# A change to a kernel

A Trainium2 kernel in raw Bass for eight cores. Each change is traced through the code before it is run; then its result is given, and at the end why.

## The inputs

From the reference program:

~~~python
kernel_name = 'mk_decoder_preln_d1_seqx_r2_6950f6'
~~~

The reference program's inputs, by name, type and shape, before any split over the cores:

~~~text
x: float32 [16, 100, 512]
ctx_1024: float32 [16, 722, 512]
L0_attn_qkv_w: float32 [1536, 512]
L0_attn_qkv_b: float32 [1536]
L0_attn_out_w: float32 [512, 512]
L0_attn_out_b: float32 [512]
L0_attn_decay_alpha: float32 [16]
L0_xattn_W_qkv: float32 [512, 1536]
L0_xattn_W_proj: float32 [512, 512]
L0_xattn_b_proj: float32 [512]
L0_ffn_router_w: float32 [16, 512]
L0_ffn_router_b: float32 [16]
L0_ffn_expert_w: float32 [16, 512, 512]
~~~

## The kernel

This version passes the check below. Parts that the changes do not touch are left out, as marked.

~~~python
from contextlib import ExitStack
import concourse.bass as bass
from concourse import mybir
F32 = mybir.dt.float32
F16 = mybir.dt.float16
ALU = mybir.AluOpType
ACT = mybir.ActivationFunctionType
AX = mybir.AxisListType
P = 128
NCORES = 8
B, T, D = 16, 100, 512
LB = B // NCORES
NTK = LB * T
S = 722
H, HD = 16, 32
E = 16
KD = D // P
HB = P // HD
NC = -(-S // P)
CS = [min(P, S - c * P) for c in range(NC)]
SH = S // 2
VW = 2 * HD + 1
NU = LB * KD
NSTEP = NU * NC
SROWS = 3 * HD
PADQ = P - T
WS = 64.0
# ... lines 28 to 33 left out
NRAW = 4
ESLOTS = 8
BANKS = 8
WARM_UP = 20
IDLE_PRODUCTS = 5
PIECES = [("qkv", 0, KD), ("qkv", 1, KD), ("qkv", 2, KD), ("ctx0", 0, KD // 2), ("ctx0", 1, KD // 2), ("xqkv", 1, KD),
          ("xqkv", 2, KD), ("wo", 0, KD), ("xqkv", 0, KD), ("ctx1", 0, KD // 2), ("expert", 0, KD), ("ctx1", 1, KD // 2),
          ("wp", 0, KD)]
PIECES += [("expert", e, KD) for e in range(1, E)]
CHUNKS = [(i, kd) for i, (_, _, n) in enumerate(PIECES) for kd in range(n)]
PIECE = {(name, k): i for i, (name, k, _) in enumerate(PIECES)}
def chunks_to(piece):
# ... lines 46 to 58 stand in the diff
    ("M4", 1, [("K", 5, 0)]),
    ((0, 0), 2, [("K", 5, 1), ("V", 1, 0), ("K", 6, 0), ("K", 6, 1), ("K", 7, 0), ("K", 7, 1)]),
    ((2, 0), 3, [("V", 1, 1), ("V", 1, 2), ("V", 1, 3), ("V", 1, 4), ("V", 1, 5)]), ((4, 3), KD, [("X", 0)]),
    (TURN_AT, 1, [("T", 0)]), (ROUTE_AT, 1, [("R", 0)]), ((6, 1), 2, [("E", 0), ("E", 1), ("E", 2)]),
    ((7, 1), 1, [("G", 0), ("I", 0)]), ((7, 3), 2, [("E", 3)]),
]
FILL_AT = {}
for _point, _units in (
        ("F1", [("K", 0, 0), ("K", 0, 1)]), ("F2", [("K", 1, 0)]), ("F3", [("K", 1, 1)]), ("F4", [("V", 0, 0)]),
        ("F5", [("V", 0, 1)]), ("F6", [("V", 0, 2)]), ("F7", [("V", 0, 3)]), ("F8", [("V", 0, 4), ("K", 2, 0)]),
        ("F9", [("K", 2, 1)]), ("F10", [("K", 3, 0), ("K", 3, 1), ("V", 0, 5)])):
    FILL_AT[_point] = [(unit, 0, 1) for unit in _units]
for _first, _parts, _units in DEALT:
    _i = POINTS.index(_first)
    for _k, _unit in enumerate(_units):
# ... lines 74 to 81 stand in the diff
    for _unit, _part, _parts in _units:
        if _part == _parts - 1:
            _at = (POINTS + ["tail1"])[POINTS.index(_point) + 1] if _point in POINTS else _point
            EVACUATE_AT.setdefault(_at, []).append(_unit)
FILL = [unit for units in FILL_AT.values() for unit, part, _ in units if part == 0]
FILL_NO = {unit: i for i, unit in enumerate(FILL)}
TURNED = [u for u in FILL if u[0] in "KVT"]
LATER = [u for u in FILL if u[0] != "E"]
SPLIT_AT, SPLIT_LO_AT = {}, {}
# ... lines 91 to 107 stand in the diff
        stack.enter_context(nc.sbuf_tensor("slab", [P, room], mybir.dt.uint8))
        cursor = [base]
        def at(name, shape, dt):
            n = mybir.dt.size(dt)
            for s in shape[1:]:
                n *= s
            t = nc.alloc_sbuf_tensor_at(name, shape, dt, offset=cursor[0])
            cursor[0] += -(-n // 32) * 32
            assert cursor[0] <= base + room, (name, cursor[0] - base - room)
            return t
        def pair(name, shape):
            return at(name + "_hi", shape, F16), at(name + "_lo", shape, F16)
        def ring(name, n, shape, dt):
            return [at(f"{name}{i}", shape, dt) for i in range(n)]
        def sem(name):
            return stack.enter_context(nc.semaphore(name))
        ident = at("ident", [P, P], F32)
        rows_place = cursor[0]
        rows = at("rows", [T, 3 * D + E], F32)
        vb_row, ob_row, pb_row = (rows[:, i * D:(i + 1) * D] for i in range(3))
        rb_row = rows[:, 3 * D:3 * D + E]
        decay_row = at("decay_row", [T, H], F32)
        qkb_col = at("qkb_col", [P, 2 * KD], F32)
        X = at("X", [T, LB, D], F32)
        xn = ring("xn", LB, [T, D], F32)
# ... lines 133 to 136 left out
        router_raw = at("router_raw", [P, KD, E], F32)
        rT_hi, rT_lo = pair("rT", [P, KD, E])
        eps_col = at("eps_col", [P, 1], F32)
        stats, mv = at("stats", [T, LB, 6], F32), at("mv", [T, LB, 2], F32)
        log_var, rstd, shift = (at(n, [T, LB], F32) for n in ("log_var", "rstd", "shift"))
        softplus = at("softplus", [T, 3, H], F32)
        sm_max, sm_sum = ring("sm_max", LB, [T, H], F32), ring("sm_sum", LB, [T, H], F32)
        negm = at("negm", [T, LB * H], F16)
        ident16 = at("ident16", [T, T], F16)
        att2 = ring("att2", 2, [T, HB, HD], F32)
        av_hi, av_lo = at("av_hi", [T, HB, HD], F32), at("av_lo", [T, HB, HD], F32)
        rden = at("rden", [T, HB], F32)
        lg, rep = (at(n, [T, LB, E + 2], F32) for n in ("lg", "rep"))
# ... lines 150 to 156 stand in the diff
        end, cursor[0] = cursor[0], rows_place
        ew_hi = at("ew0_hi", [P, KD, D], F16)
        assert cursor[0] <= rows_place + 2 * D * 4
        cursor[0] = end
        ew[0] = ew_hi, at("ew0_lo", [P, KD, D], F16)
        first = cursor[0]
        wqkv_hi, wqkv_lo = pair("wqkv", [P, 3, KD, D])
# ... lines 164 to 167 left out
        gateB = at("gateB", [P, E, NTK], F32)
# ... lines 169 to 171 left out
        plain = ring("plain", 2, [P, KD, T], F32)
# ... lines 173 to 175 left out
        for i, old in enumerate(("wx0", "ctx0", "wx1", "VA0", "wx2")):
# ... lines 177 to 179 left out
            if old == "VA0":
                plain += [at(f"plain{k}", [P, KD, T], F32) for k in (2, 3)]
# ... lines 182 to 184 left out
            elif old == "VA0":
                VA[0] = at("VA0", [P, NC, H, VW], F16)
# ... lines 187 to 201 left out
        QS = at("QS", [SROWS + 1, HB, KD, NTK], F16)
# ... lines 203 to 212 left out
        probs = ring("probs", LB, [T, KD, HB * T], F32)
        pT = ring("pT", LB, [T, KD, HB * T], F32)
        decay_bias = at("decay_bias", [T, KD, HB * T], F32)
        V1 = ring("V1", LB, [T, D], F32)
        neg_dist = at("neg_dist", [T, T], F32)
        cursor[0] = max(cursor[0], end)
        psum = stack.enter_context(nc.psum_tensor("psum", [P, BANKS, 512], F32))
        x_ld, ident_ld, rows_ld, qkb_ld, dist_ld, router_ld = (
            sem(f"{n}_ld") for n in ("x", "ident", "rows", "qkb", "dist", "router"))
        decay_ld = sem("decay_ld")
        first_ld = sem("first_ld")
        raw_ld = [sem(f"raw_ld{i}") for i in range(NRAW)]
        split_hi, split_lo, split_lo_pool, router_split = (
            sem(n) for n in ("split_hi", "split_lo", "split_lo_pool", "router_split"))
        zeros_set, eps_set, kbd_set, pad_set, ident_set = (
            sem(f"{n}_set") for n in ("zeros", "eps", "kbd", "pad", "ident"))
        sp_dve, sp_act, decay_set = sem("sp_dve"), sem("sp_act"), sem("decay_set")
        class Norm:
            def __init__(self, n):
                self.bn, self.var, self.log, self.rec, self.shift, self.xn, self.tr, self.hi, self.lo, self.bias = (
                    sem(f"ln{n}_{s}") for s in ("bn", "var", "log", "rec", "shift", "xn", "tr", "hi", "lo", "bias"))
        ln1, ln2, ln3 = Norm(1), Norm(2), Norm(3)
        ln1_xn1, k_ev, k_ev2 = sem("ln1_xn1"), sem("k_ev"), sem("k_ev2")
        qk_mm, qk_ev, v_mm, v_ev = sem("qk_mm"), sem("qk_ev"), sem("v_mm"), sem("v_ev")
        s1_mm, s1_t, s1_max, s1_exp, s1_rec, s1_nrm = (
            sem(f"s1_{n}") for n in ("mm", "t", "max", "exp", "rec", "nrm"))
        pT_tr, pT_ev, o1_mm, o1_hi, o1_lo = sem("pT_tr"), sem("pT_ev"), sem("o1_mm"), sem("o1_hi"), sem("o1_lo")
        out_mm, res1, q_mm, q_hi, q_lo = sem("out_mm"), sem("res1"), sem("q_mm"), sem("q_hi"), sem("q_lo")
        fill_mm, fill_hi, fill_free, plain_ev = sem("fill_mm"), sem("fill_hi"), sem("fill_free"), sem("plain_ev")
        ones_ld, qs_ld = sem("ones_ld"), [sem(f"qs_ld{i}") for i in range(2)]
        ks_ld = [sem(f"ks_ld{u}") for u in range(NU)]
        max_mm, max_rd, max_tr, max_ev = sem("max_mm"), sem("max_rd"), sem("max_tr"), sem("max_ev")
# ... lines 245 to 251 stand in the diff
        TOP_STEPS = 16
        def need(eng, s, v):
            if v > 0:
                eng.wait_ge(s, v)
        def filled(eng, unit):
            if unit[0] == "E":
                eng.wait_ge(plain_ev, unit[1] + 1)
            else:
                eng.wait_ge(fill_free, LATER.index(unit) + 1)
# ... lines 261 to 268 left out
        def expert_read(eng, e):
            if e < NH:
                eng.wait_ge(half_mm, e + 1)
            else:
                eng.wait_ge(e_mm, e - NH + 1)
        def add_no(e, b=None):
            return b * NH + e if e < NH else (LB - 1) * NH + e
# ... lines 276 to 299 left out
        def split_place_free(eng, piece):
            name, k, _ = PIECES[piece]
# ... lines 302 to 316 left out
            elif name == "expert":
                last = {2: [("K", KD - 1, 1), ("V", 0, NC - 1)], 3: [("K", NU - 1, 1)], 5: [("V", LB - 1, NC - 1)],
                        6: [("K", NU - 1, 1), ("V", LB - 1, NC - 1)]}[k]
                eng.wait_ge(fill_mm, max(FILL_NO[unit] for unit in last) + 1)
# ... lines 321 to 326 left out
        def bank(i, n=P, cols=512):
            return psum[0:n, i, 0:cols]
        def blocks(i, n=P, k=KD, width=P):
            return psum[0:n, i, 0:k * width].rearrange("p (k w) -> p k w", w=width)
        def tokens(b):
            return slice(b * T, b * T + T)
# ... lines 333 to 343 left out
        def _(sp):
            def load(piece):
# ... lines 346 to 353 left out
                sp.dma_start(raw_of(piece), src).then_inc(raw_ld[piece % NRAW], 16)
            sp.dma_start(X[:], x_in).then_inc(x_ld, 16)
            first, halves = raw_of(0), (slice(0, KD // 2), slice(KD // 2, KD))
            sp.dma_start(first[:, halves[0], :], qkv_w[0][:, halves[0], :]).then_inc(first_ld, 16)
            sp.dma_start(ident[:], ident_in).then_inc(ident_ld, 16)
            sp.dma_start(first[:, halves[1], :], qkv_w[0][:, halves[1], :]).then_inc(raw_ld[0], 16)
            sp.dma_start(decay_row[:], decay).then_inc(decay_ld, 16)
            sp.dma_start(neg_dist[:], dist_in).then_inc(dist_ld, 16)
            load(1)
            sp.dma_start(qkb_col[:], qk_bias).then_inc(qkb_ld, 16)
            load(2)
            sp.dma_start(rows[:], row_bias).then_inc(rows_ld, 16)
            sp.dma_start(router_raw[:], router_w).then_inc(router_ld, 16)
            for piece in range(3, PIECE["wp", 0] + 1):
                load(piece)
            def stack_queries(i):
                f = (slice(0, 1), slice(1, KD))[i]
                sp.wait_ge(q_lo, f.stop)
                for r, part in enumerate((qx_hi, qx_lo, qx_hi)):
                    sp.dma_start(QS[HD * r:HD * r + HD, :, f, :], part[:, f, :]).then_inc(qs_ld[i], 16)
            def stack_keys(u):
                filled(sp, ("K", u, 1))
                if u >= 4:
                    sp.wait_ge(st_mm, (u - 3) * NC)
                for r, part in enumerate((k_hi, k_hi, k_lo)):
                    sp.dma_start(KS[u // 2 % 2][HD * r:HD * r + HD, :, u % 2:u % 2 + 1, :],
                                 part[:, u % 4:u % 4 + 1, :]).then_inc(ks_ld[u], 16)
            sp.wait_ge(o1_mm, LB)
            for p in range(2):
                sp.dma_start(KS[p][SROWS:SROWS + 1, :, :, :], ones_in).then_inc(ones_ld, 16)
            stack_keys(0)
            stack_keys(1)
            stack_queries(0)
            stack_queries(1)
            stack_keys(2)
            stack_keys(3)
            nxt = [PIECE["expert", 1]]
            def load_next():
# ... lines 392 to 413 stand in the diff
                sp.wait_ge(e_add, add_no(E - 1) + 1 + half)
                ks = slice(half * KD // 2, (half + 1) * KD // 2)
                sp.dma_start(y_out[:, ks, :], acc[:, ks, :]).then_inc(y_st, 16)
            sp.wait_ge(y_st, 32)
        @block.gpsimd
        def _(pool):
# ... lines 420 to 424 left out
            for h in range(H):
                pool.tensor_scalar(decay_bias[:, h // HB, (h % HB) * T:(h % HB + 1) * T], neg_dist[:],
                                   softplus[:, 0, h:h + 1], None, ALU.mult).then_inc(decay_set, 1)
            def add_bias(st, b, bias):
                normalisation(pool, st, b)
                pool.tensor_tensor(X[:, b, :], X[:, b, :], bias, ALU.add).then_inc(st.bias, 1)
            def scale_probs(m):
# ... lines 432 to 435 left out
                pool.tensor_tensor(pr, pr, sm_sum[b][:, heads].unsqueeze(2).to_broadcast([T, H // 2, T]),
                                   ALU.mult).then_inc(s1_nrm, 1)
            def split(chunk):
# ... lines 439 to 445 left out
                pool.tensor_tensor(lo[:, kd, :], raw_of(piece)[:, kd, :], hi[:, kd, :],
                                   ALU.subtract).then_inc(split_lo_pool, 1)
# ... lines 448 to 457 left out
            for k in range(2):
                for chunk in chunks_of(PIECE["ctx1", k]):
# ... lines 460 to 471 left out
            for n in range(NSTEP):
# ... lines 473 to 475 left out
                pool.tensor_tensor(P_lo[r][0:m, 0:HB * T], P32[n % len(P32)][0:m, :], P_hi[r][0:m, 0:HB * T],
                                   ALU.subtract).then_inc(p_los, 1)
                if c == PV_LAG and u > 0:
                    add_parts(u - 1)
                for chunk in SPLIT_AT.get((u, c), []):
                    split(chunk)
                if (u, c) == (NU - 1, NC - 1):
                    add_parts(NU - 1)
            def add_expert(i, cols):
                need(pool, e_add, i)
# ... lines 486 to 492 stand in the diff
                t = plain[e % len(plain)][:]
                g = gateB[:, e, tokens(0)].unsqueeze(1).to_broadcast([P, KD, T])
                pool.tensor_tensor(t, t, g, ALU.mult).then_inc(plain_mul, 1)
                pool.wait_ge(plain_mul, e + 1)
                need(pool, e_add, e)
                pool.tensor_tensor(acc[:, :, tokens(0)], acc[:, :, tokens(0)], t, ALU.add).then_inc(e_add, 1)
            for e in range(NH):
                filled(pool, ("I", 1))
                pool.wait_ge(half_mul, e + 1)
                add_expert(add_no(e, 1), tokens(1))
            for e in FULL[:-1]:
                pool.wait_ge(e_mul, e - NH + 1)
                add_expert(add_no(e), slice(0, NTK))
        @block.scalar
        def _(act):
            def split(chunk):
# ... lines 509 to 511 left out
                elif kd == 0 or chunk == KD // 2:
                    act.wait_ge(raw_ld[piece % NRAW], 16 * (piece // NRAW + 1))
                if kd == 0:
                    split_place_free(act, piece)
                last = act.activation(split_of(piece)[0][:, kd, :], raw_of(piece)[:, kd, :], ACT.Copy,
                                      scale=weight_scale(piece))
                last.then_inc(split_hi, 1)
            def split_piece(name, k=0):
                for chunk in chunks_of(PIECE[name, k]):
                    split(chunk)
            def split_half(name, k, half):
                for chunk in chunks_of(PIECE[name, k])[half * KD // 2:(half + 1) * KD // 2]:
                    split(chunk)
            def inverse_std(st, b):
# ... lines 526 to 528 left out
                act.activation(rstd[:, b:b + 1], log_var[:, b:b + 1], ACT.Exp, scale=-0.5).then_inc(st.rec, 1)
            def normalised(st, b):
                act.wait_ge(st.shift, b + 1)
                act.activation(xn[b][:], X[:, b, :], ACT.Identity, bias=shift[:, b:b + 1],
                               scale=rstd[:, b:b + 1]).then_inc(st.xn, 1)
            def turned_hi(st, b, bk):
                act.wait_ge(st.tr, b + 1)
                act.activation(nT_hi[:, :, tokens(b)], blocks(bk, width=T), ACT.Copy).then_inc(st.hi, 1)
# ... lines 537 to 552 left out
            def qk_out(i):
                act.wait_ge(qk_mm, i + 1)
                src = psum[:, 4 + i % 4, 0:NTK]
                if i < KD:
                    act.activation(qT[:, i, :], src, ACT.Identity, bias=qkb_col[:, i:i + 1],
                                   scale=1.0 / WS).then_inc(qk_ev, 1)
                    return
                for j in range(HB // 2):
                    r = slice(HD * j, HD * j + HD)
                    last = act.activation(kbd[r, i - KD, :, j, :], src[r, :].rearrange("p (b t) -> p b t", b=LB),
                                          ACT.Identity, bias=qkb_col[r, i:i + 1], scale=1.0 / WS)
                last.then_inc(k_ev, 1)
# ... lines 565 to 577 left out
            def exponentials(m):
                b, hf = m // 2, m % 2
                act.wait_ge(s1_max, m + 1)
                for h in range(hf * H // 2, (hf + 1) * H // 2):
                    pr = probs[b][:, h // HB, (h % HB) * T:(h % HB + 1) * T]
                    last = act.activation(pr, pr, ACT.Exp, bias=sm_max[b][:, h:h + 1], accum_out=sm_sum[b][:, h:h + 1])
                last.then_inc(s1_exp, 1)
            def turned_probs(m):
                b, hf = m // 2, m % 2
                for f2 in range(2):
                    act.wait_ge(pT_tr, 2 * m + f2 + 1)
                    act.activation(pT[b][:, 2 * hf + f2, :], bank(turn_bank(m, f2), T, HB * T),
                                   ACT.Copy).then_inc(pT_ev, 1)
            def attended_hi(b):
                act.wait_ge(o1_mm, b + 1)
                act.activation(attT_hi[:, :, tokens(b)], blocks(ATTEND_BANK + b, width=T), ACT.Copy).then_inc(o1_hi, 1)
            def evacuate(point):
                for unit in EVACUATE_AT.get(point, []):
# ... lines 596 to 599 left out
                    if unit[0] == "E":
# ... lines 601 to 603 left out
                        act.activation(plain[e % len(plain)][:], blocks(bk, width=T), ACT.Copy).then_inc(plain_ev, 1)
                        continue
                    if unit[0] == "K":
                        _, u, hf = unit
                        if u >= 4:
                            act.wait_ge(ks_ld[u - 4], 16 * STACK_DMAS)
                        act.activation(k_hi[:, u % 4, SH * hf:SH * hf + SH], bank(bk, P, SH), ACT.Copy,
                                       scale=1.0 / WS).then_inc(fill_hi, 1)
                    elif unit[0] == "V":
                        _, b, c = unit
                        if c == 0:
                            act.wait_ge(pad_set, 1 if b == 0 else 2)
                        act.activation(VA[b][0:CS[c], c, :, 0:HD], blocks(bk, CS[c], H, HD), ACT.Copy,
                                       scale=1.0 / WS).then_inc(fill_hi, 1)
                    else:
                        act.activation(nT_hi[:, :, tokens(unit[1])], blocks(bk, width=T), ACT.Copy).then_inc(fill_hi, 1)
# ... lines 620 to 651 left out
            for f in range(KD):
                act.wait_ge(q_mm, f + 1)
                act.activation(qx_hi[:, f, :], bank(Q_BANKS[f], P, NTK), ACT.Copy, scale=1.0 / WS).then_inc(q_hi, 1)
# ... lines 655 to 658 left out
            act.activation(ident16[:], ident[0:T, 0:T], ACT.Copy).then_inc(ident_set, 1)
            def max_out(u):
                b, f = u // KD, u % KD
                act.wait_ge(max_tr, u + 1)
                act.activation(QS[SROWS:SROWS + 1, :, f, tokens(b)],
                               psum[SROWS:SROWS + 1, 2, 0:HB * T].rearrange("o (j t) -> o j t", j=HB),
                               ACT.Copy).then_inc(max_ev, 1)
            def attended_again_hi(u):
                b, f = u // KD, u % KD
                act.wait_ge(at_tr, u + 1)
                act.activation(attT_hi[:, f, tokens(b)], psum[:, 6 + u % 2, 300:300 + T], ACT.Copy).then_inc(at_hi, 1)
# ... lines 670 to 675 left out
            for n in range(NSTEP):
# ... lines 677 to 682 left out
                act.activation(P_hi[r][0:m, 0:HB * T], bank(4 + n % 2, m, HB * T), ACT.Exp, scale=SCALE)
                need(act, p_los, n - len(P32) + 1)
                act.activation(P32[n % len(P32)][0:m, :], bank(4 + n % 2, m, HB * T), ACT.Exp, scale=SCALE).then_inc(p_exp, 1)
# ... lines 686 to 688 left out
                for chunk in SPLIT_AT.get((u, c), []):
# ... lines 690 to 693 left out
                    normalised(ln3, 0)
                if (u, c) == after(ROUTE_AT, 2):
                    gate_exp(0)
            attended_again_hi(NU - 1)
            evacuate("tail1")
            inverse_std(ln3, 1)
            normalised(ln3, 1)
# ... lines 701 to 707 stand in the diff
            def split(chunk):
                piece, kd = CHUNKS[chunk]
                if chunk in ON_POOL:
                    return
                if first_of_engine(chunk):
                    split_place_free(dve, piece)
                dve.wait_ge(split_hi, chunk + 1)
                hi, lo = split_of(piece)
                dve.scalar_tensor_tensor(out=lo[:, kd, :], in0=raw_of(piece)[:, kd, :], scalar=weight_scale(piece),
                                         in1=hi[:, kd, :], op0=ALU.mult, op1=ALU.subtract).then_inc(split_lo, 1)
            def split_piece(name, k=0):
                for chunk in chunks_of(PIECE[name, k]):
                    split(chunk)
            def split_half(name, k, half):
                for chunk in chunks_of(PIECE[name, k])[half * KD // 2:(half + 1) * KD // 2]:
                    split(chunk)
            def statistics(st, b):
                dve.bn_stats(stats[:, b, :], X[:, b, :]).then_inc(st.bn, 1)
                dve.wait_ge(st.bn, b + 1)
                dve.bn_aggr(mv[:, b, :], stats[:, b, :]).then_inc(st.var, 1)
            def scale_shift(st, b):
                dve.wait_ge(st.rec, b + 1)
                dve.scalar_tensor_tensor(out=shift[:, b:b + 1], in0=mv[:, b, 0:1], scalar=-1.0, in1=rstd[:, b:b + 1],
                                         op0=ALU.mult, op1=ALU.mult).then_inc(st.shift, 1)
            def turned_lo(st, b, bk):
                dve.wait_ge(st.hi, b + 1)
                dve.scalar_tensor_tensor(out=nT_lo[:, :, tokens(b)], in0=blocks(bk, width=T), scalar=1.0,
                                         in1=nT_hi[:, :, tokens(b)], op0=ALU.mult, op1=ALU.subtract).then_inc(st.lo, 1)
# ... lines 736 to 741 left out
            dve.tensor_scalar(xn[1][:], X[:, 1, :], mv[:, 1, 0:1], rstd[:, 1:2], ALU.subtract, ALU.mult).then_inc(ln1_xn1, 1)
# ... lines 743 to 761 left out
            def keys_out(i):
                dve.wait_ge(qk_mm, i + 1)
                for j in range(HB // 2, HB):
                    r = slice(HD * j, HD * j + HD)
                    last = dve.tensor_scalar(kbd[r, i - KD, :, j, :],
                                             psum[r, 4 + i % 4, 0:NTK].rearrange("p (b t) -> p b t", b=LB), 1.0 / WS,
                                             qkb_col[r, i:i + 1], ALU.mult, ALU.add)
                last.then_inc(k_ev2, 1)
            def v_out(b):
                dve.wait_ge(v_mm, b + 1)
                dve.scalar_tensor_tensor(out=V1[b][:], in0=bank(b, T), scalar=1.0 / WS, in1=vb_row, op0=ALU.mult,
# ... lines 773 to 777 left out
            def logits(m):
# ... lines 779 to 781 left out
                dve.scalar_tensor_tensor(out=probs[b][:, f, :], in0=psum[0:T, bk:bk + 2, 0:HB * T], scalar=SCALE,
                                         in1=decay_bias[:, f, :], op0=ALU.mult, op1=ALU.add).then_inc(s1_t, 1)
                dve.wait_ge(s1_t, m + 1)
                dve.tensor_reduce(sm_max[b][:, half(hf)], by_head(b)[:, half(hf), :], AX.X, ALU.max,
# ... lines 786 to 789 left out
                dve.reciprocal(sm_sum[b][:, half(hf)], sm_sum[b][:, half(hf)]).then_inc(s1_rec, 1)
            def attended_lo(b):
                dve.wait_ge(o1_hi, b + 1)
                dve.scalar_tensor_tensor(out=attT_lo[:, :, tokens(b)], in0=blocks(ATTEND_BANK + b, width=T), scalar=1.0,
                                         in1=attT_hi[:, :, tokens(b)], op0=ALU.mult, op1=ALU.subtract).then_inc(o1_lo, 1)
            def residual(b, src, bias, done):
                dve.wait_ge(bias, b + 1)
# ... lines 797 to 805 stand in the diff
                t = tmp[i % 2][:, :, 0:n]
                if len(src.shape) == 4:
                    t = t.rearrange("p (k f) t -> p k f t", f=src.shape[2])
                    g = gateB[:, e, cols].unsqueeze(1).unsqueeze(1).to_broadcast([P, src.shape[1], src.shape[2], n])
                else:
                    g = gateB[:, e, cols].unsqueeze(1).to_broadcast([P, KD, n])
                return dve.tensor_tensor(t, src, g, ALU.mult)
            def evacuate(point):
                for unit in EVACUATE_AT.get(point, []):
                    i, bk, kind = FILL_NO[unit], fill_bank(unit), unit[0]
                    if kind == "E":
                        continue
                    if kind in "KVT":
# ... lines 819 to 821 left out
                    if kind == "K":
                        _, u, hf = unit
# ... lines 824 to 826 left out
                        last = dve.scalar_tensor_tensor(out=k_lo[:, u % 4, cols], in0=bank(bk, P, SH), scalar=1.0 / WS,
                                                        in1=k_hi[:, u % 4, cols], op0=ALU.mult, op1=ALU.subtract)
                    elif kind == "V":
                        _, b, c = unit
                        va = VA[b][0:CS[c], c, :, :]
                        last = dve.scalar_tensor_tensor(out=va[:, :, HD + 1:VW], in0=blocks(bk, CS[c], H, HD),
                                                        scalar=1.0 / WS, in1=va[:, :, 0:HD], op0=ALU.mult,
                                                        op1=ALU.subtract)
                    elif kind == "T":
                        cols = tokens(unit[1])
                        last = dve.scalar_tensor_tensor(out=nT_lo[:, :, cols], in0=blocks(bk, width=T), scalar=1.0,
                                                        in1=nT_hi[:, :, cols], op0=ALU.mult, op1=ALU.subtract)
                    elif kind == "X":
                        b = unit[1]
                        dve.wait_ge(ln2.bias, b + 1)
                        last = dve.scalar_tensor_tensor(out=X[:, b, :], in0=bank(bk, T), scalar=1.0 / WS,
                                                        in1=X[:, b, :], op0=ALU.mult, op1=ALU.add)
                    elif kind == "R":
                        b = unit[1]
# ... lines 846 to 852 stand in the diff
                    last.then_inc(fill_free, 1)
                    if kind == "X":
                        filled(dve, unit)
                        statistics(ln3, unit[1])
            keys_out(4)
            keys_out(5)
            keys_out(6)
# ... lines 860 to 866 left out
            split_piece("xqkv", 1)
# ... lines 868 to 872 left out
            split_piece("xqkv", 2)
# ... lines 874 to 879 left out
            split_piece("wo")
            evacuate("F5")
            dve.wait_ge(router_ld, 16)
            dve.tensor_scalar(rT_hi[:], router_raw[:], WS, None, ALU.mult).then_inc(router_split, 1)
            dve.wait_ge(router_split, 1)
            dve.scalar_tensor_tensor(out=rT_lo[:], in0=router_raw[:], scalar=WS, in1=rT_hi[:], op0=ALU.mult,
                                     op1=ALU.subtract).then_inc(router_split, 1)
# ... lines 887 to 904 left out
            for f in range(KD):
                dve.wait_ge(q_hi, f + 1)
                dve.scalar_tensor_tensor(out=qx_lo[:, f, :], in0=bank(Q_BANKS[f], P, NTK), scalar=1.0 / WS,
                                         in1=qx_hi[:, f, :], op0=ALU.mult, op1=ALU.subtract).then_inc(q_lo, 1)
# ... lines 909 to 916 left out
            def normalise(u):
# ... lines 918 to 922 left out
                scale = rden[:].unsqueeze(2).to_broadcast([T, HB, HD])
                dve.tensor_tensor(av_hi[:], pv[:, :, 0:HD], scale, ALU.mult).then_inc(nrm, 1)
                dve.tensor_tensor(av_lo[:], pv[:, :, HD + 1:VW], scale, ALU.mult).then_inc(nrm, 1)
            def attended_again_lo(u):
                b, f = u // KD, u % KD
                dve.wait_ge(at_hi, u + 1)
                dve.scalar_tensor_tensor(out=attT_lo[:, f, tokens(b)], in0=psum[:, 6 + u % 2, 300:300 + T], scalar=1.0,
                                         in1=attT_hi[:, f, tokens(b)], op0=ALU.mult, op1=ALU.subtract).then_inc(at_lo, 1)
# ... lines 931 to 961 left out
            def residual_with_router(b):
                dve.tensor_scalar(gsum[:, b, 5:6], gsum[:, b, 4:5], EPS, None, ALU.mult).then_inc(x2e_set, 1)
                dve.wait_ge(x2e_set, 2 * b + 1)
                dve.tensor_scalar(x2e[b][:], X[:, b, :], gsum[:, b, 5:6], None, ALU.add).then_inc(x2e_set, 1)
# ... lines 966 to 969 left out
            for n in range(NSTEP):
# ... lines 971 to 979 left out
                for chunk in SPLIT_LO_AT.get((u, c), []):
# ... lines 981 to 991 left out
            normalise(NU - 1)
            attended_again_lo(NU - 1)
            evacuate("tail2")
            scale_shift(ln3, 1)
            evacuate("tail4")
            evacuate("tail5")
# ... lines 998 to 1008 stand in the diff
                split_piece("expert", e)
            for e in FULL:
                if e + 6 < E:
                    split_piece("expert", e + 6)
                bk = EBANKS[(e - NH) % 4]
                if e < E - 1:
                    dve.wait_ge(e_mm, e - NH + 1)
                    src = psum[:, bk:bk + 2, 0:2 * NTK].rearrange("p k (f t) -> p k f t", f=2)
# ... lines 1017 to 1022 stand in the diff
                need(dve, e_add, i - 1)
                t = tmp[i % 2][:, ks, :]
                src = psum[:, EBANKS[(len(FULL) - 1) % 4] + half, 0:2 * NTK].rearrange("p (f t) -> p f t", f=2)
                dve.tensor_tensor(t, src, g, ALU.mult).then_inc(e_mul, 1)
                dve.wait_ge(e_mul, len(FULL) + half)
                dve.wait_ge(e_add, i)
                dve.tensor_tensor(acc[:, ks, :], acc[:, ks, :], t, ALU.add).then_inc(e_add, 1)
        @block.tensor
        def _(pe):
            def product(dst, stationary, moving, arrive=None, part=0, parts=1):
                n = 0
                for kd in range(KD):
                    if arrive is not None and n * parts // (3 * KD) == part:
                        arrive(kd)
                    for a, b in split3(*stationary(kd), *moving(kd)):
                        if n * parts // (3 * KD) == part:
                            mm = pe.matmul(dst, a, b, start=(n == 0), stop=(n == 3 * KD - 1), skip_group_check=parts > 1)
                        n += 1
                return mm
            def transposes(dst, src):
                for kd in range(KD):
                    last = pe.transpose(dst[:, kd, 0:T], src[0:T, kd * P:kd * P + P], ident[0:T, 0:T])
                return last
# ... lines 1046 to 1048 left out
            def arriving(name, k=0):
                return lambda kd: is_split(pe, PIECE[name, k], kd)
            def keep_warm(bk, operand, n):
                for _ in range(n):
                    pe.matmul(bank(bk, P, 2 * NTK), operand[:, 0, 0:P], operand[:, 0:2, 0:NTK], start=True, stop=True)
# ... lines 1054 to 1069 left out
            def scores(m):
                b, hf = m // 2, m % 2
                for f2 in range(2):
                    f = 2 * hf + f2
                    mm = pe.matmul(bank(score_bank(m, f2), T, HB * T), qT[:, f, tokens(b)],
                                   kbd[:, f, b, :, :].rearrange("p j t -> p (j t)"), start=True, stop=True)
                mm.then_inc(s1_mm, 1)
# ... lines 1077 to 1086 left out
            def attend(b):
                pe.wait_ge(pT_ev, 4 * b + 4)
                pe.wait_ge(v_ev, b + 1)
                for f in range(KD):
                    for j in range(HB):
                        h = f * HB + j
                        mm = pe.matmul(psum[HD * j:HD * j + HD, ATTEND_BANK + b, f * T:f * T + T],
                                       V1[b][:, h * HD:h * HD + HD], pT[b][:, f, j * T:j * T + T], start=True, stop=True)
                mm.then_inc(o1_mm, 1)
# ... lines 1096 to 1101 left out
            def expert(e, dst, cols, half_done=None, part=0, parts=1):
                hi, lo = ew[e % ESLOTS]
                mm = None
                for nb in range(KD):
# ... lines 1106 to 1108 left out
                    mm = product(dst(nb), lambda kd: (hi[:, kd, n], lo[:, kd, n]),
                                 lambda kd: (nT_hi[:, kd, cols], nT_lo[:, kd, cols]))
                    if half_done is not None and nb == KD // 2 - 1:
                        mm.then_inc(half_done, 1)
                return mm
            def fill(point):
                for unit, part, parts in FILL_AT.get(point, []):
                    i, bk, kind = FILL_NO[unit], fill_bank(unit), unit[0]
                    if i >= 2:
                        filled(pe, FILL[i - 2])
                    if kind == "K":
                        _, u, hf = unit
# ... lines 1121 to 1124 left out
                        mm = product(bank(bk, P, SH), lambda kd: (wx[1][0][:, kd, f], wx[1][1][:, kd, f]),
                                     lambda kd: (ctx_hi[b][:, kd, cols], ctx_lo[b][:, kd, cols]), None, part, parts)
                    elif kind == "V":
                        _, b, c = unit
# ... lines 1129 to 1131 left out
                        mm = product(bank(bk, CS[c]), lambda kd: (ctx_hi[b][:, kd, cols], ctx_lo[b][:, kd, cols]),
                                     lambda kd: (wx[2][0][:, kd, :], wx[2][1][:, kd, :]), None, part, parts)
                    elif kind == "X":
                        b = unit[1]
                        is_split(pe, PIECE["wp", 0])
                        mm = product(bank(bk, T), lambda kd: (attT_hi[:, kd, tokens(b)], attT_lo[:, kd, tokens(b)]),
                                     lambda kd: (wop_hi[:, kd, :], wop_lo[:, kd, :]),
                                     lambda kd: pe.wait_ge(at_lo, b * KD + kd + 1), part, parts)
                    elif kind == "T":
                        pe.wait_ge(ln3.xn, unit[1] + 1)
                        mm = transposes(blocks(bk, width=T), xn[unit[1]])
                    elif kind == "R":
# ... lines 1144 to 1146 left out
                        mm = product(bank(bk, T, E), lambda kd: (nT_hi[:, kd, tokens(b)], nT_lo[:, kd, tokens(b)]),
                                     lambda kd: (rT_hi[:, kd, :], rT_lo[:, kd, :]))
                    elif kind == "G":
                        b = unit[1]
                        pe.wait_ge(top_dve, (b + 1) * TOP_STEPS)
                        mm = pe.transpose(bank(bk, E, T), gate[:, b, :], ident[0:T, 0:T])
                    elif kind == "I":
                        pe.wait_ge(x2e_set, 2 * unit[1] + 2)
                        mm = transposes(blocks(bk, width=T), x2e[unit[1]])
                    else:
# ... lines 1157 to 1159 left out
                        mm = expert(e, lambda nb: psum[:, bk, nb * T:nb * T + T], tokens(0), None, part, parts)
                    if part == parts - 1:
                        mm.then_inc(fill_mm, 1)
# ... lines 1163 to 1202 left out
            def scores_for_max(h):
# ... lines 1204 to 1211 left out
                for i in range(2):
                    mm = pe.matmul(bank(max_bank(h) + i, T, SH), QS[0:SROWS, j, f, tokens(b)],
                                   KS[u // 2 % 2][0:SROWS, j, u % 2, SH * i:SH * i + SH], start=True, stop=True)
                mm.then_inc(max_mm, 1)
            def turn_max(u):
# ... lines 1217 to 1219 left out
                for j in range(HB):
                    mm = pe.matmul(psum[SROWS:SROWS + 1, 2, j * T:j * T + T], negm[:, u * HB + j:u * HB + j + 1],
                                   ident16[:], start=True, stop=True)
                mm.then_inc(max_tr, 1)
            def weighted_values(n):
# ... lines 1225 to 1234 left out
                for j in range(HB):
# ... lines 1236 to 1238 left out
                    mm = pe.matmul(psum[:, 6 + u % 2, o:o + HD + 1], P_lo[r][0:m, q], VA[b][0:m, c, h, 0:HD + 1],
                                   start=False, stop=(c == NC - 1), skip_group_check=True)
                mm.then_inc(pv_mm, 1)
# ... lines 1242 to 1245 left out
            def warm_until(unit, n):
                filled(pe, FILL[FILL_NO[unit] - 2])
                keep_warm(fill_bank(unit), wop_hi, n)
# ... lines 1249 to 1256 left out
            for n in range(NSTEP):
# ... lines 1258 to 1262 left out
                for j in range(HB):
                    mm = pe.matmul(psum[0:m, 4 + n % 2, j * T:j * T + T],
                                   KS[u // 2 % 2][:, j, u % 2, c * P:c * P + m], QS[:, j, f, tokens(b)],
                                   start=True, stop=True)
                mm.then_inc(st_mm, 1)
# ... lines 1268 to 1273 left out
                fill((u, c))
                if (u, c) in IDLE_AT:
                    warm_until(IDLE_AT[u, c], IDLE_PRODUCTS)
                if c == HB - 1 and u + 1 < NU:
                    turn_max(u + 1)
            for n in range(NSTEP - PV_LAG, NSTEP):
                weighted_values(n)
# ... lines 1281 to 1295 stand in the diff
                expert(e, lambda nb: psum[:, bk, nb * T:nb * T + T], tokens(1)).then_inc(half_mm, 1)
            for i, e in enumerate(FULL):
                bk = EBANKS[i % 4]
                if i >= 4:
                    pe.wait_ge(e_mul, i - 3)
                elif bk == 0:
                    pe.wait_ge(fill_free, len(LATER))
                    pe.wait_ge(plain_ev, NH)
                else:
                    pe.wait_ge(half_mul, max(k + 1 for k, bank in enumerate(HALF_BANKS) if bank in (bk, bk + 1)))
                is_split(pe, PIECE["expert", e])
                expert(e, lambda nb: psum[:, bk + nb // 2, nb % 2 * NTK:nb % 2 * NTK + NTK], slice(0, NTK),
                       e_mm if e == E - 1 else None).then_inc(e_mm, 1)
def kernel(x, ctx_1024, L0_attn_qkv_w, L0_attn_qkv_b, L0_attn_out_w, L0_attn_out_b, L0_attn_decay_alpha,
           L0_xattn_W_qkv, L0_xattn_W_proj, L0_xattn_b_proj, L0_ffn_router_w, L0_ffn_router_b, L0_ffn_expert_w):
    import numpy as np
    import concourse.bacc as bacc
    from concourse.bass_utils import run_bass_kernel_spmd
# ... lines 1314 to 1324 left out
    tokens = np.arange(T, dtype=np.float32)
    shared = {
# ... lines 1327 to 1331 left out
        "expert_w": whole(np.asarray(L0_ffn_expert_w).reshape(E, KD, P, D).transpose(0, 2, 1, 3)),
# ... lines 1333 to 1351 left out
~~~

## The check

Each version is built for the chip and then run in the instruction-level simulator with its race detector on. The run must end, and the outputs must be finite and agree with the reference within bounds. A version can fail by a data race, a semaphore race, a deadlock, NaN or inf, wrong values, a read of memory that it has not written, or a refusal by the build. The simulator fills memory that was never written with NaN and refuses most reads of bytes that still belong to an earlier tile.

## Change 1, to the kernel above

~~~diff
--- before.py
+++ after.py
@@ -46,13 +46,13 @@
     return sum(n for _, _, n in PIECES[:piece + 1])
 def chunks_of(piece):
     return range(chunks_to(piece) - PIECES[piece][2], chunks_to(piece))
-NH = 7
+NH = 8
 STEPS = [(u, c) for u in range(NU) for c in range(NC)]
 STD_AT, NORM_AT, TURN_AT, ROUTE_AT = (5, 2), (5, 3), (5, 4), (6, 0)
 def after(step, n):
     return STEPS[STEPS.index(step) + n]
 IDLE_AT = {(5, 1): ("T", 0), (5, 2): ("T", 0), (5, 3): ("T", 0), (5, 5): ("R", 0)}
-IDLE_TAIL = {"tail4": (("T", 1), 10), "tail6": (("G", 1), 8)}
+GATE_SCALE = 4096.0
 POINTS = [f"M{j}" for j in range(HB + 1)] + STEPS
 DEALT = [
     ("M0", 2, [("K", 4, 0), ("K", 4, 1)]),
@@ -74,8 +74,8 @@
         for _part in range(_parts):
             FILL_AT.setdefault(POINTS[_i + _k * _parts + _part], []).append((_unit, _part, _parts))
 for _point, _units in (
-        ("tail1", [("E", 4)]), ("tail2", [("X", 1)]), ("tail3", [("E", 5)]), ("tail4", [("T", 1), ("E", 6)]),
-        ("tail5", [("R", 1)]), ("tail6", [("G", 1), ("I", 1)])):
+        ("tail1", [("E", 4)]), ("tail2", [("X", 1)]), ("tail3", [("E", 5), ("E", 6)]), ("tail4", [("T", 1), ("E", 7)]),
+        ("tail5", [("R", 1)]), ("tail6", [("I", 1)])):
     FILL_AT[_point] = [(unit, 0, 1) for unit in _units]
 EVACUATE_AT = {}
 for _point, _units in FILL_AT.items():
@@ -91,17 +91,18 @@
 ON_POOL = {i for i, (piece, _) in enumerate(CHUNKS) if PIECES[piece][0].startswith("ctx")}
 for _unit, _piece in ((e, PIECE["expert", e]) for e in range(1, NH)):
     _hi = {4: (2, 3, 4, 5), 5: (1, 4, 5, 5)}.get(_unit, (1, 2, 3, 5))
-    _lo = {4: ((4, 4), (4, 5), (5, 4), (5, 4)), 5: ((5, 4), (6, 4), (6, 5), (6, 5)),
-           6: ((7, 1), (7, 2), (7, 4), (7, 5))}.get(_unit, ((_unit, 2), (_unit, 4), (_unit, 4), (_unit + 1, 1)))
+    _lo = {4: ((4, 4), (4, 4), (4, 5), (5, 2)), 5: ((5, 4), (5, 5), (6, 1), (6, 2)), 6: ((6, 4), (6, 5), (6, 5), (7, 1)),
+           7: ((7, 2), (7, 4), (7, 4), (7, 5))}.get(_unit, ((_unit, 2), (_unit, 4), (_unit, 4), (_unit + 1, 1)))
     for _c, _point, _chunk in zip(_hi, _lo, chunks_of(_piece)):
         SPLIT_AT.setdefault((_unit, _c), []).append(_chunk)
         SPLIT_LO_AT.setdefault(_point, []).append(_chunk)
-HALF_BANKS = (2, 3, 4, 5, 6, 7, 2)
+HALF_BANKS = (2, 3, 4, 7, 6, 5, 2, 3)
 FULL = list(range(NH, E))
-EBANKS = (0, 4, 6, 2)
+EBANKS = (0, 6, 4, 2)
+GATE_GROUPS = ((7, 0, range(0, 5)), (6, 0, range(5, 10)), (5, 0, range(10, 15)), (3, KD * T, range(15, E)))
 def decoder_layer(nc, x_in, ctx_in, qkv_w, out_w, xqkv_w, xproj_w, router_w, expert_w, qk_bias, row_bias, decay,
                   ident_in, dist_in, ones_in, y_out):
-    gate_dram = nc.dram_tensor("gate_scratch", [LB, E, T], F32, kind="Internal").ap()
+    gate_dram = nc.dram_tensor("gate_scratch", [E, T], F32, kind="Internal").ap()
     with ExitStack() as stack:
         base = -(-nc.sbuf_base // 64) * 64
         room = nc.sbuf_usable_end - base - 128
@@ -150,7 +151,8 @@
         top8 = at("top8", [T, LB, 8], F32)
         mask, ex, gate = (at(n, [T, LB, E], F32) for n in ("mask", "ex", "gate"))
         gsum = at("gsum", [T, LB, 8], F32)
-        gateT = ring("gateT", LB, [E, T], F32)
+        gateT = at("gateT", [E, T], F32)
+        gate_hi, gate_lo = (at(n, [T, E], F16) for n in ("gate_hi", "gate_lo"))
         raw = ring("raw", NRAW, [P, KD * D], F32)
         wop_hi, wop_lo = pair("wop", [P, KD, D])
         ew = [None] * ESLOTS
@@ -245,7 +247,8 @@
         st_mm, p_exp, p_los, pv_mm = sem("st_mm"), sem("p_exp"), sem("p_los"), sem("pv_mm")
         nrm, att_rd, at_tr, at_hi, at_lo = sem("nrm"), sem("att_rd"), sem("at_tr"), sem("at_hi"), sem("at_lo")
         lg_set, top_dve, lg_exp, x2e_set = (sem(n) for n in ("lg_set", "top_dve", "lg_exp", "x2e_set"))
-        gate_out, gate_ld = sem("gate_out"), [[sem(f"gate_ld{b}_{part}") for part in range(2)] for b in range(LB)]
+        gate_out, gate_ld = sem("gate_out"), [sem(f"gate_ld{part}") for part in range(2)]
+        gate_split, gate_mm, gate_ev = sem("gate_split"), sem("gate_mm"), sem("gate_ev")
         half_mm, half_mul, plain_mul = sem("half_mm"), sem("half_mul"), sem("plain_mul")
         e_mm, e_mul, e_add, y_st = sem("e_mm"), sem("e_mul"), sem("e_add"), sem("y_st")
         STACK_DMAS = 3
@@ -392,22 +395,18 @@
                 if nxt[0] < len(PIECES):
                     load(nxt[0])
                     nxt[0] += 1
-            def send_gates(b):
-                filled(sp, ("G", b))
-                sp.dma_start(gate_dram[b], gateT[b][:]).then_inc(gate_out, 16)
-                sp.wait_ge(gate_out, 16 * (b + 1))
+            def send_gates():
+                filled(sp, ("G", 0))
+                sp.dma_start(gate_dram[:], gateT[:]).then_inc(gate_out, 16)
+                sp.wait_ge(gate_out, 16)
                 for part in range(2):
                     es = slice(part * NH, NH if part == 0 else E)
-                    sp.dma_start(gateB[:, es, tokens(b)],
-                                 gate_dram[b][es, :].partition_broadcast(P)).then_inc(gate_ld[b][part], 16)
+                    sp.dma_start(gateB[:, es, tokens(0)], gate_dram[es, :].partition_broadcast(P)).then_inc(gate_ld[part], 16)
             for u in range(NU - 1):
                 load_next()
                 if u + 4 < NU:
                     stack_keys(u + 4)
-            send_gates(0)
-            while nxt[0] <= PIECE["expert", NH - 1 + NRAW]:
-                load_next()
-            send_gates(1)
+            send_gates()
             while nxt[0] < len(PIECES):
                 load_next()
             for half in range(2):
@@ -486,7 +485,7 @@
                 a = acc[:, :, cols]
                 t = tmp[i % 2][:, :, 0:cols.stop - cols.start]
                 pool.tensor_tensor(a, a, t, ALU.add).then_inc(e_add, 1)
-            pool.wait_ge(gate_ld[0][0], 16)
+            pool.wait_ge(gate_ld[0], 16)
             filled(pool, ("I", 0))
             for e in range(NH):
                 filled(pool, ("E", e))
@@ -701,7 +700,15 @@
             evacuate("tail3")
             evacuate("tail4")
             gate_exp(1)
-            for e in range(NH, E):
+            def gates_out():
+                for k, (bk, o, es) in enumerate(GATE_GROUPS):
+                    act.wait_ge(gate_mm, k + 1)
+                    act.activation(gateB[:, es.start:es.stop, tokens(1)],
+                                   psum[:, bk, o:o + len(es) * T].rearrange("p (e t) -> p e t", t=T), ACT.Copy,
+                                   scale=1.0 / GATE_SCALE).then_inc(gate_ev, 1)
+            split_piece("expert", NH)
+            gates_out()
+            for e in range(NH + 1, E):
                 split_piece("expert", e)
         @block.vector
         def _(dve):
@@ -797,9 +804,14 @@
                 dve.scalar_tensor_tensor(out=X[:, b, :], in0=src, scalar=1.0 / WS, in1=X[:, b, :], op0=ALU.mult,
                                          op1=ALU.add).then_inc(done, 1)
                 dve.wait_ge(done, b + 1)
+            def gates_spread(b, e):
+                if b == 0:
+                    dve.wait_ge(gate_ld[0 if e < NH else 1], 16)
+                else:
+                    dve.wait_ge(gate_ev, next(k for k, (_, _, es) in enumerate(GATE_GROUPS) if e in es) + 1)
             def multiply(i, e, src, cols):
                 for b in range(cols.start // T, cols.stop // T):
-                    dve.wait_ge(gate_ld[b][0 if e < NH else 1], 16)
+                    gates_spread(b, e)
                 keys_stacked(dve)
                 need(dve, e_add, i - 1)
                 n = cols.stop - cols.start
@@ -846,7 +858,7 @@
                         last = dve.scalar_tensor_tensor(out=lg[:, b, 0:E], in0=bank(bk, T, E), scalar=1.0 / WS,
                                                         in1=rb_row, op0=ALU.mult, op1=ALU.add)
                     elif kind == "G":
-                        last = dve.tensor_copy(gateT[unit[1]][:], bank(bk, E, T))
+                        last = dve.tensor_copy(gateT[:], bank(bk, E, T))
                     else:
                         keys_stacked(dve)
                         last = dve.tensor_copy(acc[:, :, tokens(unit[1])], blocks(bk, width=T))
@@ -998,11 +1010,16 @@
             largest_logits(1)
             router_softmax(1)
             gates(1)
+            dve.tensor_scalar(gate_hi[:], gate[:, 1, :], GATE_SCALE, None, ALU.mult).then_inc(gate_split, 1)
+            dve.wait_ge(gate_split, 1)
+            dve.scalar_tensor_tensor(out=gate_lo[:], in0=gate[:, 1, :], scalar=GATE_SCALE, in1=gate_hi[:], op0=ALU.mult,
+                                     op1=ALU.subtract).then_inc(gate_split, 1)
             residual_with_router(1)
+            split_piece("expert", NH)
             evacuate("tail6")
-            for e in range(NH, NH + 3):
-                split_piece("expert", e)
             for e in range(NH):
+                if e in (3, 5):
+                    split_piece("expert", NH + e // 2)
                 dve.wait_ge(half_mm, e + 1)
                 multiply(add_no(e, 1), e, blocks(HALF_BANKS[e], width=T), tokens(1)).then_inc(half_mul, 1)
             for e in range(NH + 3, NH + 6):
@@ -1017,6 +1034,8 @@
                     multiply(add_no(e), e, src, slice(0, NTK)).then_inc(e_mul, 1)
             for half in range(2):
                 dve.wait_ge(e_mm, len(FULL) + half)
+                for b in range(LB):
+                    gates_spread(b, E - 1)
                 g = gateB[:, E - 1, :].unsqueeze(1).to_broadcast([P, 2, NTK])
                 ks = slice(2 * half, 2 * half + 2)
                 i = add_no(E - 1)
@@ -1281,15 +1300,24 @@
             fill("tail1")
             turn_attended(NU - 1)
             for i in range(2, 6):
-                if f"tail{i}" in IDLE_TAIL:
-                    warm_until(*IDLE_TAIL[f"tail{i}"])
                 fill(f"tail{i}")
+            def spread_gates():
+                pe.wait_ge(gate_split, 2)
+                for bk, o, es in GATE_GROUPS:
+                    for j, e in enumerate(es):
+                        for i, part in enumerate((gate_hi, gate_lo)):
+                            mm = pe.matmul(psum[:, bk, o + j * T:o + j * T + T], part[:, e:e + 1].to_broadcast([T, P]),
+                                           ident16[:], start=(i == 0), stop=(i == 1))
+                    mm.then_inc(gate_mm, 1)
             pe.wait_ge(at_lo, NU)
             for e in range(NH):
-                if e == 2:
-                    warm_until(*IDLE_TAIL["tail6"])
+                bk = HALF_BANKS[e]
+                if e == 3:
+                    spread_gates()
                     fill("tail6")
-                bk = HALF_BANKS[e]
+                for k, (gate_bank, _, _) in enumerate(GATE_GROUPS):
+                    if e >= 3 and gate_bank == bk:
+                        pe.wait_ge(gate_ev, k + 1)
                 if bk in HALF_BANKS[:e]:
                     pe.wait_ge(half_mul, HALF_BANKS.index(bk) + 1)
                 is_split(pe, PIECE["expert", e])
~~~

### Trace

1. The hunks in order:
   - `NH` goes 7 to 8. `IDLE_TAIL` goes and `GATE_SCALE` comes.
   - Tail fills become E4; X1; E5,E6; T1,E7; R1; I1, with no ("G", 1).
   - The split schedule of experts 4 to 7 moves.
   - `HALF_BANKS`, `EBANKS` and `GATE_GROUPS` are set anew.
   - `gate_dram` and `gateT` shrink to one batch. fp16 `gate_hi` and `gate_lo` are added.
   - `gate_ld` becomes two semaphores, and `gate_split`, `gate_mm`, `gate_ev` are new.
   - SP sends only batch 0's gates, and Pool waits on `gate_ld[0]`.
   - ACT gains `gates_out` between expert 8 and experts 9 to 15.
   - DVE gains `gates_spread`, the gate split and a new order of expert splits.
   - PE gains `spread_gates` at e == 3 and `gate_ev` waits.

2. Space and semaphores. Two `gateT` tiles of 400 bytes (padded to 416) become one, and two 32-byte tiles are added, so SBUF use falls by 352 bytes. Semaphores change by -4 +2 +3 = +1; a count of the printed names gives about 120, against the 256 on the core, of which some are reserved. Both hold.

3. Counts under NH = 8. Pool's batch-0 adds are 0..7, the halves are `add_no(e, 1)` = 8..15, and the full experts are 8 + e = 16..23. `FULL` is 8..15. DVE splits 8 before the loop, 8 + 3//2 = 9 at e = 3, 8 + 5//2 = 10 at e = 5, then 11..13, then 14 and 15 through `e + 6 < E`. ACT splits 8, then 9..15. The orders agree and each chunk is split once.

4. Does the tail fill order lock up? `if i >= 2: filled(pe, FILL[i - 2])` gives: E5 waits for E4, E6 for X1, T1 for E5, E7 for E6, R1 for T1, I1 for E7. ACT runs `evacuate("tail1")`, `normalised(ln3, 1)`, tail3, tail4. X1 is evacuated by DVE in "tail2" and feeds ACT's normalisation; neither needs E5 or E6. T1 needs `ln3.xn` at 2, which ACT gives before E5's evacuation. No cycle. The removed `warm_until` waited on the same `FILL[i-2]` as `fill` does.

5. Split schedule. Expert 4 has its high parts at (4,2..5) and low at (4,4),(4,4),(4,5),(5,2). Expert 7 has high at (7,1),(7,2),(7,3),(7,5) and low at (7,2),(7,4),(7,4),(7,5). The last pair share a step: DVE waits for ACT's split within step 47. ACT there needs PE's scores and Pool's `p_los`; the printed lines show no need of DVE's later work. Expert 7's raw place is loaded by SP's seventh `load_next`. The wait in `split_place_free` for k = 7 is in left-out lines, so its earliest time cannot be settled here.

6. `spread_gates`. The stationary operand is `part[:, e:e + 1].to_broadcast([T, P])`, 100 partitions by 128 columns with step 0; the moving operand is `ident16`, [100, 100] fp16. The output at [p, t] is gate[t, e] on every partition, high plus low. A gate of at most 1 times 4096 fits fp16, and ACT divides by 4096. Each two-matmul group closes before the next `start=True`, so the zero-region rule in the Trainium skill's PSUM page costs nothing: clearing bits keeps data. Columns: five experts fill 0..499; group 3 fills 400..499 of bank 3.

7. Who writes the gate parts? DVE writes `gate_hi`, waits for `gate_split` 1, then writes `gate_lo`; PE waits for 2. The read of `gate[:, 1, :]` follows `gates(1)`, whose body is left out. Whether its last step waits is not printed.

8. Does bank 3 lose expert 1's half? Half 1 lies in columns 0..399 and is finished when group 3 writes 400..499. Could DVE read half 1 while PE writes the gate columns? DVE runs `evacuate("tail6")` before its half loop, and I1's `fill_mm` comes from a PE instruction after `spread_gates`. The skill's TensorE page says matmuls complete in program order, so every gate matmul is done before DVE reads any half. Closed.

9. Does PE overwrite gates not yet read? e = 3 writes bank 7 after `gate_ev` 1; e = 4 bank 6 after 2; e = 5 bank 5 after 3; e = 6 bank 2 after `half_mul` 1; e = 7 bank 3 after `gate_ev` 4 and `half_mul` 2. Full experts: banks 6,7 wait for `half_mul` 5, banks 4,5 for 6, banks 2,3 for 8, and the later ones for `e_mul` i-3. The last, i = 7, uses bank 2 in both PE and DVE. Earlier tenants: banks 6 and 7 are covered by `at_lo` NU. Bank 5's last exponentials precede the last `weighted_values`, whose waits are left out.

10. Reads against reads in bank 3. ACT reads 400..499 after `gate_mm` 4; DVE reads half 1 after `gate_ev` 1 only. Nothing orders the two reads. The PSUM page counts two reading engines in one bank and quadrant as a collision. In time, ACT's fourth copy can start at `gate_mm` 4, while DVE still has to wait for the I1 transposes, evacuate them and multiply half 0. ACT normally finishes first, but a late ACT could overlap. No bytes are shared and neither writes.

11. Can the ring lock? ACT's expert 8 needs `half_mm` 1, which PE gives at e = 0. PE at e = 3 needs `gate_split`, which DVE gives before its split of expert 8. I1 needs `x2e_set` 4, also before that split. DVE then waits for ACT's 8 and for I1. At e = 3 DVE waits for ACT's 9, which follows `gates_out` and needs `half_mm` 2. PE's e = 6 needs half 0, which needs `e_add` 7 from Pool, which needs E0..E6, I0 and batch 0's gates. All advance.

12. `gateB`. The DMA writes `tokens(0)` and ACT writes `tokens(1)`: disjoint bytes. Readers wait for `gate_ld` by part and `gate_ev` by group; expert 15 needs 4, and the final halves call `gates_spread` for both batches. SP waits for `gate_out` 16 before it reads the DRAM scratch.

13. Weighing. The counts, bank reuse and waits hold. The riskiest new access is PE's write into bank 3 beside half 1; `evacuate("tail6")` ahead of DVE's loop closes it. What remains is the unordered pair of reads in bank 3, possible rather than certain, and the unseen place wait for expert 7. The forecast is a pass, with a bank conflict as the main doubt.

Verdict before the run: it passes the check (chance of passing: 69 in 100).

### Result

The version failed with a data race.

~~~text
PsumBankConflict: PSUM bank conflict (core 0): DVE READ(psum) and the earlier Activation READ(psum) both use PSUM bank 3, partitions 0-31, and nothing orders them: the earlier instruction is Activation instruction #314 and engine DVE is only synchronized with Activation instructions through #311.
Prior Instruction I-1186 : ACT Activation wait:S[gate_mm]>=4 out=[dt.float32@gateB_105_set+3100:[[3200, 128], [1, 100]]] in=[dt.float32@psum_set+1936:[[4096, 128], [1, 100]], 0, 0.000244140625, 0] func=ActivationFunctionType.Copy  update:S[gate_ev]++1
Current Instruction I-1806 : DVE TensorTensor wait:S[e_add]>=8 out=[dt.float32@tmp1_135_set:[[800, 128], [200, 4], [1, 100]]] in=[dt.float32@psum_set+1536:[[4096, 128], [1, 400]], dt.float32@gateB_105_set+300:[[3200, 128], [0, 4], [1, 100]]] op=AluOpType.mult  update:S[half_mul]++1
~~~

## Trying a fix

Step 10 found this. DVE's half 1, bank 3, waits for `e_add` 8 and `gate_ev` 1, which is Activation #311; the fourth gate copy is #314, announced by `gate_ev` 4. The half loop needs each bank's own gate count before it reads.

~~~diff
--- before.py
+++ after.py
@@ -1022,4 +1022,7 @@
                     split_piece("expert", NH + e // 2)
                 dve.wait_ge(half_mm, e + 1)
+                for k, (gate_bank, _, _) in enumerate(GATE_GROUPS):
+                    if gate_bank == HALF_BANKS[e]:
+                        dve.wait_ge(gate_ev, k + 1)
                 multiply(add_no(e, 1), e, blocks(HALF_BANKS[e], width=T), tokens(1)).then_inc(half_mul, 1)
             for e in range(NH + 3, NH + 6):
~~~

Half 1 now follows ACT's last read of bank 3. The waits at banks 7, 6 and 5 repeat what PE already awaited. No cycle arises: `evacuate("tail6")` already needs PE past `spread_gates`, and ACT's `gates_out` needs only expert 8's split and `gate_mm`. No space or semaphore is added. What remains is a later fault that the first one hid, such as in left-out place waits. Chance of passing: 88 in 100.

The patched version passed the check.

The run confirms that the patch orders half 1 behind ACT's fourth copy, and the check passes; the patched version was not run on a chip. The patch cures the fault. Given up is the overlap of half 1 with that copy. The added waits for banks 7, 6 and 5, and for half 7, repeat PE's. PE could instead wait for `gate_ev` 4 before `fill("tail6")`, since DVE evacuates I1 before its half loop; no run tested that.

## Why change 1 failed

The deciding rule, in the message and in the Trainium skill's PSUM page, is that two engines may not access one bank and quadrant together, reads against reads included, even at disjoint columns. Before the change the gates of both batches reached `gateB` by DMA, so ACT had no gate copy to read from the banks of the halves. By that page an overlap on a chip raises PSUM_COLLISION, and colliding readers mostly get wrong data; no run here shows whether the two reads would meet in time.

The trace in hindsight. Step 10 reached the exact pair and the rule, then set them aside: "No bytes are shared and neither writes." The page it cites counts disjoint columns and reads against reads as collisions, and the check looks for an order, not for likely timing. "ACT normally finishes first" was an estimate, not an ordering.

Step 8 closes a different pair, PE's write against DVE's read, and is sound for that. Step 9 asks about bank 3 only for PE's overwrites. Step 13 then names step 8's pair as the riskiest access and leaves the real fault as "the main doubt". Its "The counts, bank reuse and waits hold" was false of the waits, since step 10 had just found a pair that no wait orders. That gap, seen in printed lines, should have outranked the rest. The other doubt, expert 7's place wait, was no established fault; the patched version passes without touching it.

To carry over. When new data is packed into spare columns of a PSUM bank, list every engine's access to that bank and quadrant, reads included, and require that a wait, or a chain of waits, orders each pair on different engines; disjoint columns and likely timing do not order them.
